# Multi-head attention with coherence gating, a field term and output mapping

A Trainium2 kernel in raw Bass, and a series of changes to it. Each change is traced through the code, then its result is given.

The kernel runs attention for four batches, with 16 heads taken in four groups per batch. Split projections go through DRAM scratch into the three-slot buffer `stack`, one half of the heads at a time. The tensor engine interleaves two score passes: S events, whose maxima go back into `stack` as extra rows, and T events twelve steps behind, whose exponentials weight the values. Apart from weighting the values, all other tensor work is a list of jobs in `ORDER`, placed, but for the three in `BEFORE`, by step in `JOB_STEPS` and, for the first batch, `FIRST_STEPS`; the first 14 rotate over four PSUM banks and the rest share `job_ps`, save the last batch's `out` jobs. Every order between engines and transfers is an explicit semaphore wait, with `job_filled` counting the jobs.

## The inputs

The reference program's inputs, by name, type and shape:

~~~text
x: float32 [4, 512, 256]
cond_256: float32 [4, 64]
L0_cond_Wqkv: float32 [768, 256]
L0_cond_bqkv: float32 [768]
L0_cond_Wout: float32 [256, 256]
L0_cond_bout: float32 [256]
L0_cond_Wc1: float32 [256, 320]
L0_cond_bc1: float32 [256]
L0_cond_Wc2: float32 [16, 256]
L0_cond_bc2: float32 [16]
L0_cond_We1: float32 [256, 64]
L0_cond_be1: float32 [256]
L0_cond_We2: float32 [256, 256]
L0_cond_be2: float32 [256]
L0_cond_ln_g: float32 [256]
L0_cond_ln_b: float32 [256]
L1_cond_q_right: float32 [4, 64]
L1_cond_spectral_gate: float32 [1, 1, 1, 64]
~~~

## The kernel

This version passes the check below. Parts that the changes do not touch are left out, as marked.

~~~python
from contextlib import ExitStack
import concourse.bass as bass
from concourse import mybir
ALU = mybir.AluOpType
ACT = mybir.ActivationFunctionType
AX_X = mybir.AxisListType.X
F32 = mybir.dt.float32
F32R = mybir.dt.float32r
P = 128
B, S, E = 4, 512, 256
H, HD, CD = 16, 16, 64
KT = E // P
IT = S // P
HG = 4
G = H // HG
GF = HG * HD
VW = 32
FI = 0.3 * 0.7
COH_EPS = 1e-8
LN_EPS = 1e-5
SCALE = float(HD) ** -0.5
PER_BATCH = G * IT * 2
STEPS = B * PER_BATCH
LEAD = 12
TERMS = 3
ROWS = TERMS * HD
HALF_SLOTS = 3
JOB_STEPS = {"q0": -20, "k0": -18, "q1": -6, "k1": -4, "v0": -2, "v1": 4, "coh0": 6, "coh1": 10, "z": 11, "zt": 13,
             "max0": 9, "max1": 17, "max2": 25, "max3": 33, "field": 27,
             "tok0": 24, "tok1": 32, "tok2": 40, "tok3": 48, "back0": 34, "back1": 50, "out0": 52, "out1": 54}
FIRST_STEPS = {"dk1": 0, "q0": 1, "k0": 2, "q1": 3, "k1": 4, "v0": 5, "v1": 6, "cond": 7, "norms": 7, "fpre": 8,
               "max0": 9, "coh0": 10, "coh1": 11, "z": 13, "zt": 15, "fpair": 16, "flog": 18}
BEFORE = ["dq0", "dk0", "dq1"]
EARLY = 14
LATE = ("q0", "q1", "k0", "k1", "out0", "out1")
def jobs_by_step():
    table = {}
    for b in range(B):
        steps = {**JOB_STEPS, **(FIRST_STEPS if b == 0 else {})}
        for name, step in steps.items():
            table.setdefault(PER_BATCH * b + step, []).append((name, b))
    return table
JOBS = jobs_by_step()
LAST_STEP = max(JOBS)
ORDER = [(name, 0) for name in BEFORE] + [job for n in range(LAST_STEP + 1) for job in JOBS.get(n, [])]
PLACE = {job: n for n, job in enumerate(ORDER)}
def weigh_at(n):
    k, odd = divmod(n - LEAD - 3, 2)
    return k if not odd and 0 <= k < STEPS // 2 else None
def events():
    order = []
    for n in range(STEPS + LEAD):
        if n < STEPS:
            order.append(("S", n))
        if n >= LEAD:
            order.append(("T", n - LEAD))
    return order
EVENTS = events()
SLOT = {event: n % 2 if n < LEAD else (n - LEAD + 2) % 3 for n, event in enumerate(EVENTS)}
AHEAD = {event: next((e for e in reversed(EVENTS[:n]) if SLOT[e] == SLOT[event]), None)
         for n, event in enumerate(EVENTS)}
def before_in_bank(job):
    n = PLACE[job]
    if n < EARLY:
        return ORDER[n - 4] if n >= 4 else None
    return ORDER[n - 1] if n > EARLY else last_early(0)
def last_early(bank):
    return ORDER[max(n for n in range(EARLY) if n % 4 == bank)]
ROW_BV, ROW_BOUT, ROW_Q, ROW_GATE, ROW_END = 0, 256, 512, 1024, 1088
# ... lines 70 to 72 left out
LEFT = [[(1, 0), (-1, 1), (-1, 2), (-1, 3)], [(1, 1), (1, 0), (-1, 3), (1, 2)],
        [(1, 2), (1, 3), (1, 0), (-1, 1)], [(1, 3), (-1, 2), (1, 1), (1, 0)]]
RIGHT = [[(1, 0), (1, 1), (1, 2), (1, 3)], [(-1, 1), (1, 0), (-1, 3), (1, 2)],
         [(-1, 2), (1, 3), (1, 0), (-1, 1)], [(-1, 3), (-1, 2), (1, 1), (1, 0)]]
def wait(eng, sem, value):
    if value > 0:
        eng.wait_ge(sem, value)
def slot_of(half):
    return half % HALF_SLOTS, half // HALF_SLOTS
def build(nc, x, xT, wdirT, wqkvT, wc1T, wc2T, we2T, woutT, w64, rows, small, cols, pe_table, identity, out):
    with ExitStack() as ctx:
        def sb(name, shape, dt=F32):
            return ctx.enter_context(nc.sbuf_tensor(name, shape, dt))
        def sem(name):
            return ctx.enter_context(nc.semaphore(name))
# ... lines 88 to 148 left out
        pair_ps = [ctx.enter_context(nc.psum_tensor(f"pair_ps{i}", [P, 2, S], F32)) for i in range(3)]
        o_ps = ctx.enter_context(nc.psum_tensor("o_ps", [P, S], F32))
        job_ps = ctx.enter_context(nc.psum_tensor("job_ps", [P, S], F32))
        scratch = nc.dram_tensor("qk_scratch", (2 * B, 4, P, S), F32, kind="Internal").ap()
        fa_rows = nc.dram_tensor("fa_rows", (B, S), F32, kind="Internal").ap()
        ld_dir, ld_col, ld_qk, ld_wv, ld_wc, ld_ident = map(
            sem, ("ld_dir", "ld_col", "ld_qk", "ld_wv", "ld_wc", "ld_ident"))
        ld_x, ld_w64, ld_row, ld_small, ld_we2, ld_wc2, ld_pe, ld_wo, ld_tok = map(
            sem, ("ld_x", "ld_w64", "ld_row", "ld_small", "ld_we2", "ld_wc2", "ld_pe", "ld_wo", "ld_tok"))
        ones_done, w_split = sem("ones_done"), sem("w_split")
        x_hi_done, x_lo_done = sem("x_hi_done"), sem("x_lo_done")
        job_filled = sem("job_filled")
        dir_hi_done, dir_lo_done = sem("dir_hi_done"), sem("dir_lo_done")
        q_hi_done, q_lo_done = sem("q_hi_done"), sem("q_lo_done")
        side_written = [sem(f"side_written{side}") for side in range(2)]
        stack_loaded = [[sem(f"stack_loaded{n}_{turn}") for turn in range(2)] for n in range(HALF_SLOTS)]
        s_filled, s_reduced, t_filled, exp_done = sem("s_filled"), sem("s_reduced"), sem("t_filled"), sem("exp_done")
        max_rows_done, max_loaded = sem("max_rows_done"), sem("max_loaded")
        av_done, o_raw_done = sem("av_done"), sem("o_raw_done")
        v_new_done, v_ready, v_blank = sem("v_new_done"), sem("v_ready"), sem("v_blank")
        v_step, v_sum_done = sem("v_step"), sem("v_sum_done")
        h_ready, ez_done, coh_done = sem("h_ready"), sem("ez_done"), sem("coh_done")
        norm_step, fvec_done, oT_ready = sem("norm_step"), sem("fvec_done"), sem("oT_ready")
        y_done, out_ready, out_stored, last_filled = (
            sem("y_done"), sem("out_ready"), sem("out_stored"), sem("last_filled"))
        pool_step, diag_done, norms_done = sem("pool_step"), sem("diag_done"), sem("norms_done")
        cond_done, fpre_done, bn_step, fpair_done, fpairT_done = (
            sem("cond_done"), sem("fpre_done"), sem("bn_step"), sem("fpair_done"), sem("fpairT_done"))
        fmax_done, fexp_done, frec_done, fatt_done, fa_written, fa_loaded, wf_done = map(
            sem, ("fmax_done", "fexp_done", "frec_done", "fatt_done", "fa_written", "fa_loaded", "wf_done"))
        def read_out(job):
# ... lines 180 to 191 left out
        def wait_job(eng, job):
            wait(eng, job_filled, PLACE[job] + 1)
        def bank(job):
            n = PLACE[job] % 4 if PLACE[job] < EARLY else 0
            return (job_ps[:, :], o_ps[:, :], pair_ps[2][:, 0, :], pair_ps[2][:, 1, :])[n]
        block = ctx.enter_context(nc.Block())
        @block.sync
        def _(sp):
# ... lines 200 to 215 left out
            def load_x(b):
                wait(sp, x_lo_done, b)
                if b == 1:
                    wait_job(sp, ("dk1", 0))
                sp.dma_start(x_raw[:, :, :], xT.rearrange("(k p) (b s) -> b p k s", p=P, b=B)[b]).then_inc(ld_x, 16)
            def load_tokens(b):
                wait(sp, y_done, b)
                sp.dma_start(x_tok[:, :, :], x.rearrange("b (i p) e -> b p i e", p=P)[b]).then_inc(ld_tok, 16)
            def write_qk(half):
                dst = scratch[half].rearrange("n p s -> p n s")
                for side in range(2):
                    wait(sp, q_hi_done, 2 * half + side + 1)
                    sp.dma_start(dst[:, 1 + side], qk_hi[:, side].bitcast(F32)).then_inc(side_written[side], 16)
                    wait(sp, q_lo_done, 2 * half + side + 1)
                    sp.dma_start(dst[:, 3 * side], qk_lo[:, side].bitcast(F32)).then_inc(side_written[side], 16)
            def read_stack(half):
                slot, turn = slot_of(half)
                for side in range(2):
                    sp.wait_ge(side_written[side], 32 * (half + 1))
                wait(sp, t_filled, 16 * (half - HALF_SLOTS + 1))
                first = 2 if half == 0 else 0
                if half < HALF_SLOTS:
                    sp.wait_ge(ones_done, 1)
                src = scratch[half].rearrange("n (r a h) s -> a r n h s", r=HD, a=2)
                for a in range(2):
                    for t, (q_part, k_part) in enumerate(((1, 3), (1, 2), (0, 2))):
                        dst = stack[64 * a + t * HD:64 * a + (t + 1) * HD, :, 4 * slot + first:4 * slot + 4, :]
                        loaded, before = stack_loaded[slot][(3 * a + t) % 2], (3 * a + t) // 2
                        if before:
                            sp.wait_ge(loaded, 16 * (3 * turn + before))
                        sp.dma_start(dst.bitcast(F32), src[a][:, q_part:k_part + 1:k_part - q_part, first:4, :]
                                     ).then_inc(loaded, 16)
            def load_field(b):
                wait(sp, oT_ready, KT * b)
                sp.wait_ge(fa_written, 16)
                sp.dma_start(fa_now[:, :], fa_rows[b:b + 1].to_broadcast([P, S])).then_inc(fa_loaded, 16)
            def store(b):
                for half in range(2):
                    sp.wait_ge(out_ready, 2 * b + half + 1)
                    sp.dma_start(out.rearrange("b (i p) e -> b p i e", p=P)[b][:, 2 * half:2 * half + 2, :],
                                 y[:, 2 * half:2 * half + 2, :]).then_inc(out_stored, 16)
            load_x(1)
            write_qk(0)
            read_stack(0)
            write_qk(1)
            read_stack(1)
            for b in range(B):
# ... lines 263 to 265 left out
                if b == 0:
                    load_tokens(0)
                    sp.dma_start(wo[:, :, :], woutT.rearrange("(k p) n -> p k n", p=P)).then_inc(ld_wo, 16)
                    sp.wait_ge(fatt_done, 1)
                    sp.dma_start(fa_rows, fexp[:, :]).then_inc(fa_written, 16)
                if b:
                    store(b - 1)
                load_field(b)
                if b + 2 < B:
                    load_x(b + 2)
                if b + 1 < B:
                    write_qk(2 * b + 3)
                    read_stack(2 * b + 3)
                    load_tokens(b + 1)
            store(B - 1)
            sp.wait_ge(out_stored, 32 * B)
        @block.gpsimd
        def _(pool):
            count = [0]
            def chain(ins):
                ins.then_inc(pool_step, 1)
                count[0] += 1
                pool.wait_ge(pool_step, count[0])
            def split_weights(n, c0, c1, loaded):
                pool.wait_ge(loaded, 16)
                nc.gpsimd.tensor_copy(w_hi[:, :, c0:c1], w_raw[:, :, c0:c1]).then_inc(w_split, 1)
                pool.wait_ge(w_split, 2 * n + 1)
                nc.gpsimd.tensor_tensor(w_lo[:, :, c0:c1], w_raw[:, :, c0:c1], w_hi[:, :, c0:c1].bitcast(F32),
                                        ALU.subtract).then_inc(w_split, 1)
            def x_low(b):
                pool.wait_ge(x_hi_done, b + 1)
                nc.gpsimd.tensor_tensor(x_lo[:, b % 2], x_raw[:, :, :], x_hi[:, b % 2].bitcast(F32),
                                        ALU.subtract).then_inc(x_lo_done, 1)
            def sum_values(b):
                pool.wait_ge(v_new_done, 2 * (b + 1))
                wait(pool, fvec_done, b)
                nc.gpsimd.tensor_tensor(v_sum[:, :, :], v_new[:, 0:2], v_new[:, 2:4], ALU.add).then_inc(v_step, 1)
                pool.wait_ge(v_step, 2 * b + 1)
                nc.gpsimd.tensor_tensor(v_sum[:, 0], v_sum[:, 0], v_sum[:, 1], ALU.add).then_inc(v_step, 1)
                pool.wait_ge(v_step, 2 * b + 2)
                nc.gpsimd.tensor_tensor(v_sum[:, 0], v_sum[:, 0], bv4[:, :], ALU.add).then_inc(v_sum_done, 1)
            def values(b, g):
                pool.wait_ge(v_new_done, 2 * (b + 1))
                wait(pool, av_done, IT * (G * (b - 1) + g + 1) if b else 0)
                src = v_new[:, :, g * GF:(g + 1) * GF].rearrange("p i (h d) -> p i h d", h=HG)
                bias = row[:, ROW_BV + g * GF:ROW_BV + (g + 1) * GF].rearrange("p (h d) -> p h d", h=HG)
                nc.gpsimd.tensor_tensor(vals[:, :, g * HG:(g + 1) * HG, 0:HD], src,
                                        bias.unsqueeze(1).to_broadcast([P, IT, HG, HD]), ALU.add).then_inc(v_ready, 1)
            chain(nc.gpsimd.memset(n_half[:, :], -0.5))
            chain(nc.gpsimd.memset(n_ones[:, :], 1.0))
            nc.gpsimd.memset(vals[:, :, :, :], 0.0).then_inc(v_blank, 1)
            pool.wait_ge(v_blank, 1)
            nc.gpsimd.memset(vals[:, :, :, HD:HD + 1], 1.0).then_inc(v_blank, 1)
            pool.wait_ge(v_blank, 2)
            split_weights(0, 0, 2 * E, ld_qk)
            split_weights(1, 2 * E, 3 * E, ld_wv)
            split_weights(2, 3 * E, 4 * E, ld_wc)
            pool.wait_ge(ld_w64, 16)
            q_T = c64[:, W64_COND:W64_END].rearrange("d (n c) -> d n c", n=2)
            chain(nc.gpsimd.tensor_tensor(n_sq[:, :, :], q_T, q_T, ALU.mult))
# ... lines 326 to 328 left out
            chain(nc.gpsimd.tensor_tensor(n_ss[:, :], n_ss[:, :], n_half[:, :], ALU.pow))
            pool.wait_ge(ld_ident, 16)
            nc.gpsimd.tensor_tensor(n_diag[:, :, :], ident[0:CD, 0:CD].unsqueeze(1).to_broadcast([CD, 2, CD]),
                                    n_ss[:, :].unsqueeze(2).to_broadcast([CD, 2, CD]), ALU.mult).then_inc(diag_done, 1)
            pool.wait_ge(ld_col, 16)
            chain(nc.gpsimd.tensor_scalar(nbc2[:, :], col[:, COL_BC2:COL_BC2 + 1], -1.0, None, ALU.mult))
            pool.wait_ge(ld_row, 16)
            chain(nc.gpsimd.tensor_scalar(bv4[:, :], row[:, ROW_BV:ROW_BV + E], 4.0, None, ALU.mult))
            x_low(1)
            for g in range(G):
                values(0, g)
            sum_values(0)
            pool.wait_ge(bn_step, 2)
            chain(nc.gpsimd.tensor_scalar(fstat[:, 2:3], fstat[:, 1:2], LN_EPS, None, ALU.add))
            chain(nc.gpsimd.tensor_tensor(fstat[:, 4:5], fstat[:, 2:3], n_half[0:B, 0:1], ALU.pow))
            pool.wait_ge(fpre_done, 1)
            chain(nc.gpsimd.tensor_scalar(fld[:, 1, :], fld[:, 0, :], fstat[:, 0:1], fstat[:, 4:5],
                                          ALU.subtract, ALU.mult))
            chain(nc.gpsimd.tensor_tensor(fld[:, 2, :], fld[:, 1, :], srow[:, SMALL_G:SMALL_G + E], ALU.mult))
            chain(nc.gpsimd.tensor_tensor(fld[:, 1, :], fld[:, 2, :], srow[:, SMALL_B:SMALL_B + E], ALU.add))
            pairs = fld[:, 1, :].rearrange("b (n two) -> b n two", two=2)
            nc.gpsimd.tensor_tensor(fpair[:, :], pairs[:, :, 0], pairs[:, :, 1], ALU.add).then_inc(fpair_done, 1)
            q_in = row[:, ROW_Q:ROW_Q + 2 * E].rearrange("p (n c d) -> p n c d", n=2, c=4)
            pool.wait_ge(norms_done, 1)
            chain(nc.gpsimd.tensor_tensor(q_ss[:, 1, :], q_ss[:, 1, :], row[:, ROW_GATE:ROW_GATE + CD], ALU.mult))
            for n in range(2):
                chain(nc.gpsimd.tensor_tensor(q_all[:, 0, n, :, :], q_in[:, n],
                                              q_ss[:, n, :].unsqueeze(1).to_broadcast([P, 4, CD]), ALU.mult))
            chain(nc.gpsimd.tensor_scalar(q_all[:, 1, :, :, :], q_all[:, 0, :, :, :], -1.0, None, ALU.mult))
            pool.wait_ge(w_split, 6)
            for c in range(4):
                for k in range(4):
                    s, n = LEFT[c][k]
                    nc.gpsimd.tensor_copy(left[:, k, c, :], q_all[:, (1 - s) // 2, 0, n, :]).then_inc(pool_step, 1)
                    s, n = RIGHT[k][c]
                    nc.gpsimd.tensor_copy(right[:, k, c, :], q_all[:, (1 - s) // 2, 1, n, :]).then_inc(pool_step, 1)
                    count[0] += 2
            pool.wait_ge(frec_done, 1)
            nc.gpsimd.tensor_scalar(fexp[:, :], fexp[:, :], fstat[:, 7:8], FI, ALU.mult,
                                    ALU.mult).then_inc(fatt_done, 1)
            pool.wait_ge(pool_step, count[0])
            for k in range(4):
                dst = amap if k == 0 else prod
                chain(nc.gpsimd.tensor_tensor(
                    dst[:, :, :, :], left[:, k].unsqueeze(2).to_broadcast([P, 4, 4, CD]),
                    right[:, k].unsqueeze(1).to_broadcast([P, 4, 4, CD]), ALU.mult))
                if k:
                    chain(nc.gpsimd.tensor_tensor(amap[:, :, :, :], amap[:, :, :, :], prod[:, :, :, :], ALU.add))
            diagonal = amap[:, :, :, :].rearrange("p c k d -> p (c k) d")[:, 0:16:5, :]
            chain(nc.gpsimd.tensor_scalar(diagonal, diagonal, 1.0, None, ALU.add))
            def apply_map(dst, tmp, src, n):
                d4 = dst.rearrange("p i (c d) -> p i c d", c=4)
                t4 = tmp.rearrange("p i (c d) -> p i c d", c=4)
                s4 = src.rearrange("p i (c d) -> p i c d", c=4)
                for k in range(4):
                    yield (d4 if k == 0 else t4, amap[:, :, k].unsqueeze(1).to_broadcast([P, n, 4, CD]),
                           s4[:, :, k].unsqueeze(2).to_broadcast([P, n, 4, CD]))
            tmp = prod[:, :, :, :].rearrange("p a b d -> p a (b d)")
            pool.wait_ge(ld_wo, 16)
            for k, (dst, a, s) in enumerate(apply_map(wf[:, :, :], tmp[:, 0:KT], wo[:, :, :], KT)):
                chain(nc.gpsimd.tensor_tensor(dst, a, s, ALU.mult))
                if k in (1, 2):
                    chain(nc.gpsimd.tensor_tensor(wf[:, :, :], wf[:, :, :], tmp[:, 0:KT], ALU.add))
            nc.gpsimd.tensor_tensor(wf[:, :, :], wf[:, :, :], tmp[:, 0:KT], ALU.add).then_inc(wf_done, 1)
            pool.wait_ge(wf_done, 1)
            def y_map(b):
                pool.wait_ge(ld_tok, 16 * (b + 1))
                chain(nc.gpsimd.tensor_tensor(x_tok[:, :, :], x_tok[:, :, :],
                                              row[:, ROW_BOUT:ROW_BOUT + E].unsqueeze(1).to_broadcast([P, IT, E]),
                                              ALU.add))
                wait(pool, out_stored, 32 * b)
                for k, (dst, a, s) in enumerate(apply_map(y[:, :, :], tmp, x_tok[:, :, :], IT)):
                    chain(nc.gpsimd.tensor_tensor(dst, a, s, ALU.mult))
                    if k in (1, 2):
                        chain(nc.gpsimd.tensor_tensor(y[:, :, :], y[:, :, :], tmp, ALU.add))
                nc.gpsimd.tensor_tensor(y[:, :, :], y[:, :, :], tmp, ALU.add).then_inc(y_done, 1)
            y_map(0)
            for b in range(1, B):
# ... lines 407 to 414 left out
        def _(act):
            def exponentials(t):
                act.wait_ge(t_filled, t + 1)
                if t % 2 == 0:
                    wait(act, av_done, t // 2 - 1)
                ps = pair_ps[SLOT["T", t]]
                nc.scalar.activation(probs[:, t % 4, :, :], ps[:, :, :], ACT.Exp, scale=SCALE).then_inc(exp_done, 1)
            def x_high(b):
                act.wait_ge(ld_x, 16 * (b + 1))
                if b >= 2:
                    wait_job(act, ("coh1", b - 2))
                nc.scalar.activation(x_hi[:, b % 2], x_raw[:, :, :], ACT.Copy).then_inc(x_hi_done, 1)
            def direct_high(job):
                wait_job(act, job)
                side, pair = "qk".index(job[0][1]), int(job[0][2])
                m = COL_PART + 2 * pair + side
                wait(act, dir_lo_done, 2 * pair + side - 1)
                nc.scalar.activation(dir_part[:, side, :], bank(job), ACT.Identity, bias=col[:, m:m + 1],
                                     scale=col[:, COL_MASK + side:COL_MASK + side + 1]).then_inc(dir_hi_done, 1)
            def qk_high(job):
                name, b = job
                side, half = "qk".index(name[0]), int(name[1])
                wait_job(act, job)
                wait(act, side_written[side], 32 * (2 * b + half))
                m = COL_BQK + 2 * side + half
                nc.scalar.activation(qk_hi[:, side, :], bank(job), ACT.Identity,
                                     bias=col[:, m:m + 1]).then_inc(q_hi_done, 1)
            def values(job):
                name, b = job
                half = int(name[1])
                wait_job(act, job)
                wait(act, v_ready, G * b)
                wait(act, v_sum_done, b)
                nc.scalar.activation(v_new[:, 2 * half:2 * half + 2, :],
                                     bank(job).rearrange("p (i e) -> p i e", i=2), ACT.Copy).then_inc(v_new_done, 1)
            def max_row(job):
                name, b = job
                g = int(name[3])
                slot, _ = slot_of(2 * b + g // 2)
                wait_job(act, job)
                wait(act, max_loaded, 16 * (G * b + g))
                nc.scalar.activation(max_rows[:, :], bank(job)[0:16, 0:P], ACT.Copy).then_inc(max_rows_done, 1)
                act.wait_ge(max_rows_done, G * b + g + 1)
                first = 4 * slot + 2 * (g % 2)
                dst = stack[ROWS:64 + ROWS + 1:64, 0, first:first + 2, :].bitcast(F32)
                act.dma_start(dst.rearrange("a h (i p) -> a (h i) p", p=P),
                              max_rows[:, :].bitcast(F32)).then_inc(max_loaded, 16)
            def hidden(job):
                name, b = job
                blk = int(name[3])
                wait_job(act, job)
                if b:
                    wait_job(act, ("z", b - 1))
                nc.scalar.activation(hT[:, blk, :], bank(job), ACT.Tanh,
                                     bias=percond[:, blk, b:b + 1]).then_inc(h_ready, 1)
            def logit_exp(job):
                b = job[1]
                wait_job(act, job)
                if b:
                    wait_job(act, ("zt", b - 1))
                else:
                    act.wait_ge(pool_step, 8)
                nc.scalar.activation(ez[:, :], bank(job)[:, 0:P], ACT.Exp, scale=-1.0,
                                     bias=nbc2[:, 0:1]).then_inc(ez_done, 1)
            def attention_out(gg):
                act.wait_ge(av_done, IT * (gg + 1))
                if gg:
                    wait_job(act, (f"tok{(gg - 1) % G}", (gg - 1) // G))
                nc.scalar.activation(o_raw[:, :], o_ps[:, :], ACT.Copy).then_inc(o_raw_done, 1)
            def condition(job):
                wait_job(act, job)
                for blk in range(KT):
                    nc.scalar.activation(percond[:, blk, :], bank(job)[:, blk * B:(blk + 1) * B], ACT.Identity,
                                         bias=col[:, COL_BC1 + blk:COL_BC1 + blk + 1]).then_inc(cond_done, 1)
                    nc.scalar.activation(hE[:, blk, :], bank(job)[:, (KT + blk) * B:(KT + blk + 1) * B], ACT.Relu,
                                         bias=col[:, COL_BE1 + blk:COL_BE1 + blk + 1]).then_inc(cond_done, 1)
            def field_logits(job):
                wait_job(act, job)
                act.wait_ge(fmax_done, 1)
                nc.scalar.activation(fexp[:, :], bank(job)[0:B, :], ACT.Exp, bias=fstat[:, 5:6],
                                     accum_out=fstat[:, 6:7]).then_inc(fexp_done, 1)
            def evacuate(job):
                kind = job[0].rstrip("0123")
# ... lines 498 to 515 left out
                elif kind == "fpre":
                    wait_job(act, job)
                    act.wait_ge(bn_step, 1)
                    nc.scalar.activation(fld[:, 0, :], bank(job)[0:B, 0:E], ACT.Copy).then_inc(fpre_done, 1)
                elif kind == "fpair":
# ... lines 521 to 541 left out
        def _(dve):
            def reduce_scores(u):
                dve.wait_ge(s_filled, u + 1)
                gg, pair, i = u // 8, u % 8 // IT, u % IT
                if u % 8 == 0 and gg >= 2:
                    wait_job(dve, (f"max{(gg - 2) % G}", (gg - 2) // G))
                nc.vector.tensor_reduce(maxima[:, gg % 2, :, pair, i], pair_ps[SLOT["S", u]][:, :, :], AX_X,
                                        ALU.max, negate=True).then_inc(s_reduced, 1)
            def direct_low(job):
                side, pair = "qk".index(job[0][1]), int(job[0][2])
                dve.wait_ge(dir_hi_done, 2 * pair + side + 1)
                m = COL_DIR + 2 * pair + side
                nc.vector.scalar_tensor_tensor(out=stack[:, side, pair, :], in0=bank(job), scalar=col[:, m:m + 1],
                                               in1=dir_part[:, side, :].bitcast(F32), op0=ALU.add,
                                               op1=ALU.subtract).then_inc(dir_lo_done, 1)
            def qk_low(job):
                name, b = job
                side, half = "qk".index(name[0]), int(name[1])
                dve.wait_ge(q_hi_done, 4 * b + 2 * half + side + 1)
                m = COL_BQK + 2 * side + half
                nc.vector.scalar_tensor_tensor(out=qk_lo[:, side, :], in0=bank(job), scalar=col[:, m:m + 1],
                                               in1=qk_hi[:, side, :].bitcast(F32),
                                               op0=ALU.add, op1=ALU.subtract).then_inc(q_lo_done, 1)
            def coherence(job):
                b = job[1]
                wait_job(dve, job)
                nc.vector.tensor_scalar(coh[:, b % 2], bank(job)[:, 0:P].rearrange("p (i w) -> p i w", i=IT)[:, :, 0:H],
                                        COH_EPS / (1.0 - FI), (1.0 + COH_EPS) / (1.0 - FI),
                                        ALU.mult, ALU.add).then_inc(coh_done, 1)
            def normalise(job):
                name, b = job
                g = int(name[3])
                wait_job(dve, job)
                t4 = bank(job).rearrange("p (i h w) -> p i h w", i=IT, h=HG)
                dve.wait_ge(coh_done, b + 1)
                nc.vector.tensor_tensor(den[:, :, :], t4[:, :, :, HD],
                                        coh[:, b % 2, :, g * HG:(g + 1) * HG], ALU.mult).then_inc(norm_step, 1)
                dve.wait_ge(norm_step, 3 * (G * b + g) + 1)
                nc.vector.reciprocal(rden[:, :, :], den[:, :, :]).then_inc(norm_step, 1)
                dve.wait_ge(norm_step, 3 * (G * b + g) + 2)
                if b and g % 2 == 0:
                    wait_job(dve, (f"back{g // 2}", b - 1))
                nc.vector.tensor_tensor(
                    o_tok[:, :, g * GF:(g + 1) * GF].rearrange("p i (h d) -> p i h d", h=HG),
                    t4[:, :, :, 0:HD], rden[:, :, :].unsqueeze(3).to_broadcast([P, IT, HG, HD]),
                    ALU.mult).then_inc(norm_step, 1)
            def attention_back(job):
                name, b = job
                blk = int(name[4])
                wait_job(dve, job)
                dve.wait_ge(fvec_done, b + 1)
                dve.wait_ge(fa_loaded, 16 * (b + 1))
                if b:
                    wait_job(dve, ("out1", b - 1))
                nc.vector.scalar_tensor_tensor(out=oT[:, blk, :], in0=fa_now[:, :], scalar=fvec[:, blk:blk + 1],
                                               in1=bank(job), op0=ALU.mult, op1=ALU.add).then_inc(oT_ready, 1)
            def output(job):
                name, b = job
                half = int(name[3])
                if b == B - 1:
                    dve.wait_ge(last_filled, half + 1)
                    ps = pair_ps[0][:, half, :]
                else:
                    wait_job(dve, job)
                    ps = bank(job)
                dve.wait_ge(y_done, b + 1)
                nc.vector.tensor_tensor(
                    y[:, 2 * half:2 * half + 2, :], ps.rearrange("p (i e) -> p i e", i=2),
                    y[:, 2 * half:2 * half + 2, :], ALU.add).then_inc(out_ready, 1)
            def evacuate(job):
                kind = job[0].rstrip("0123")
                if kind in ("dq", "dk"):
                    direct_low(job)
                elif kind in ("q", "k"):
                    qk_low(job)
                elif kind == "zt":
                    coherence(job)
                elif kind == "tok":
                    normalise(job)
                elif kind == "back":
                    attention_back(job)
                elif kind == "out":
                    output(job)
                elif kind == "field":
                    wait_job(dve, job)
                    nc.vector.tensor_copy(fvec[:, :], bank(job)[:, 0:KT]).then_inc(fvec_done, 1)
                elif kind == "fpre":
                    wait_job(dve, job)
                    nc.vector.bn_stats(fbn[:, :], bank(job)[0:B, 0:E]).then_inc(bn_step, 1)
                    dve.wait_ge(bn_step, 1)
                    nc.vector.bn_aggr(fstat[:, 0:2], fbn[:, :]).then_inc(bn_step, 1)
                elif kind == "flog":
                    wait_job(dve, job)
                    nc.vector.tensor_reduce(fstat[:, 5:6], bank(job)[0:B, :], AX_X, ALU.max,
                                            negate=True).then_inc(fmax_done, 1)
                    dve.wait_ge(fexp_done, 1)
                    nc.vector.reciprocal(fstat[:, 7:8], fstat[:, 6:7]).then_inc(frec_done, 1)
            nc.vector.memset(stack[:, 1, 2:, :].bitcast(F32), 1.0).then_inc(ones_done, 1)
            dve.wait_ge(x_hi_done, 1)
            nc.vector.tensor_tensor(x_lo[:, 0], x_raw[:, :, :], x_hi[:, 0].bitcast(F32),
                                    ALU.subtract).then_inc(x_lo_done, 1)
            dve.wait_ge(ld_col, 16)
            for name in ("dq0", "dk0"):
                direct_low((name, 0))
            for n in range(LAST_STEP + 2):
                if n < STEPS:
# ... lines 648 to 657 left out
        def _(pe):
            def claim(job):
                if before_in_bank(job):
                    wait(pe, *read_out(before_in_bank(job)))
            def split_product(out_ap, stat, mov):
                for n, (k, a, c) in enumerate(((0, 0, 0), (1, 0, 0), (0, 1, 0), (1, 1, 0), (0, 0, 1), (1, 0, 1))):
                    ins = nc.tensor.matmul(out_ap, stat(a, k), mov(c, k), start=(n == 0), stop=(n == 3 * KT - 1))
                return ins
            w = (w_hi, w_lo)
            xs = (x_hi, x_lo)
            def direct(job):
                claim(job)
                pair = int(job[0][2])
                c0 = 256 * pair + (P if job[0][1] == "k" else 0)
                pe.wait_ge(ld_dir, 16 * (pair + 1))
                for k in range(KT):
                    ins = nc.tensor.matmul(bank(job), w_dir[:, k, c0:c0 + P], x_raw[:, k, :],
                                           start=(k == 0), stop=(k == KT - 1))
                ins.then_inc(job_filled, 1)
# ... lines 677 to 693 left out
            def logits(job):
                claim(job)
                b = job[1]
                pe.wait_ge(h_ready, KT * (b + 1))
                pe.wait_ge(ld_wc2, 16)
                for k in range(KT):
                    for i in range(IT):
                        ins = nc.tensor.matmul(bank(job)[i * VW:(i + 1) * VW, 0:P], wc2[:, k, :],
                                               hT[:, k, i * P:(i + 1) * P], start=(k == 0), stop=(k == KT - 1))
                ins.then_inc(job_filled, 1)
            def logits_back(job):
                claim(job)
                pe.wait_ge(ez_done, job[1] + 1)
                nc.tensor.transpose(bank(job)[:, 0:P], ez[:, :], ident[:, :]).then_inc(job_filled, 1)
            def maxima_rows(job):
                claim(job)
                gg = G * job[1] + int(job[0][3])
                pe.wait_ge(s_reduced, 8 * (gg + 1))
                pe.wait_ge(ld_ident, 16)
                nc.tensor.transpose(bank(job)[0:16, 0:P], maxima[:, gg % 2].rearrange("p a h i -> p (a h i)"),
                                    ident[:, :]).then_inc(job_filled, 1)
            def field_out(job):
                claim(job)
                pe.wait_ge(v_sum_done, job[1] + 1)
                for blk in range(KT):
                    ins = nc.tensor.matmul(bank(job)[:, blk:blk + 1], v_sum[:, 0, blk * P:(blk + 1) * P],
                                           vals[:, 0, 0, HD:HD + 1], start=True, stop=True)
                ins.then_inc(job_filled, 1)
            def by_tokens(job):
                claim(job)
                pe.wait_ge(o_raw_done, G * job[1] + int(job[0][3]) + 1)
                for i in range(IT):
                    ins = nc.tensor.transpose(bank(job)[:, i * P:(i + 1) * P], o_raw[:, i * P:(i + 1) * P], ident[:, :])
                ins.then_inc(job_filled, 1)
            def by_features(job):
                claim(job)
                blk = int(job[0][4])
                pe.wait_ge(norm_step, 3 * (G * job[1] + 2 * blk + 2))
                for i in range(IT):
                    ins = nc.tensor.transpose(bank(job)[:, i * P:(i + 1) * P], o_tok[:, i, blk * P:(blk + 1) * P],
                                              ident[:, :])
                ins.then_inc(job_filled, 1)
            def output(job):
                half, b = int(job[0][3]), job[1]
                pe.wait_ge(wf_done, 1)
                pe.wait_ge(oT_ready, KT * (b + 1))
                if b == B - 1:
                    ps, done = pair_ps[0][:, half, :], last_filled
                    pe.wait_ge(exp_done, STEPS)
                else:
                    claim(job)
                    ps, done = bank(job), job_filled
                for tile in range(2):
                    i = 2 * half + tile
                    for k in range(KT):
                        ins = nc.tensor.matmul(ps[:, tile * E:(tile + 1) * E], oT[:, k, i * P:(i + 1) * P], wf[:, k, :],
                                               start=(k == 0), stop=(k == KT - 1))
                ins.then_inc(done, 1)
            def condition(job):
                claim(job)
                pe.wait_ge(ld_w64, 16)
                for n, c0 in enumerate((W64_C1, W64_C1 + P, W64_E1, W64_E1 + P)):
                    ins = nc.tensor.matmul(bank(job)[:, n * B:(n + 1) * B], c64[:, c0:c0 + P],
                                           c64[:, W64_COND:W64_COND + B], start=True, stop=True)
                ins.then_inc(job_filled, 1)
            def field_pre(job):
                claim(job)
                pe.wait_ge(cond_done, 4)
                pe.wait_ge(ld_we2, 16)
                pe.wait_ge(ld_small, 16)
                for k in range(KT):
                    nc.tensor.matmul(bank(job)[0:B, 0:E], hE[:, k, :], we2[:, k, :], start=(k == 0), stop=False)
                pe.wait_ge(pool_step, 2)
                nc.tensor.matmul(bank(job)[0:B, 0:E], n_ones[0:1, 0:B], srow[0:1, SMALL_BE2:SMALL_BE2 + E],
                                 start=False, stop=True).then_inc(job_filled, 1)
# ... lines 769 to 807 left out
            def slot_free(event):
                if AHEAD[event]:
                    kind, n = AHEAD[event]
                    pe.wait_ge(s_reduced if kind == "S" else exp_done, n + 1)
                elif SLOT[event] == 2:
                    for n in (2, 3):
                        pe.wait_ge(*read_out(last_early(n)))
            def scores_for_max(u):
                gg, pair, i = u // 8, u % 8 // IT, u % IT
                slot, turn = slot_of(gg // 2)
                p = 4 * slot + 2 * (gg % 2) + pair
                if gg == 0:
                    if i == 0:
                        pe.wait_ge(dir_lo_done, 2 * (pair + 1))
                elif u % 16 == 0 or u == 8:
                    for n in range(2):
                        pe.wait_ge(stack_loaded[slot][n], 48 * (turn + 1))
                slot_free(("S", u))
                for a in range(2):
                    ins = nc.tensor.matmul(pair_ps[SLOT["S", u]][:, a, :],
                                           stack[64 * a:64 * a + ROWS, 0, p, i * P:(i + 1) * P],
                                           stack[64 * a:64 * a + ROWS, 1, p, :], start=True, stop=True)
                ins.then_inc(s_filled, 1)
            def scores(t):
                gg, j, pair = t // 8, t % 8 // 2, t % 2
                slot, _ = slot_of(gg // 2)
                p = 4 * slot + 2 * (gg % 2) + pair
                if t % 8 == 0:
                    pe.wait_ge(max_loaded, 16 * (gg + 1))
                slot_free(("T", t))
                for a in range(2):
                    ins = nc.tensor.matmul(pair_ps[SLOT["T", t]][:, a, :],
                                           stack[64 * a:64 * a + ROWS + 1, 1, p, j * P:(j + 1) * P],
                                           stack[64 * a:64 * a + ROWS + 1, 0, p, :], start=True, stop=True)
                ins.then_inc(t_filled, 1)
# ... lines 843 to 868 left out
def kernel(x, cond_256, L0_cond_Wqkv, L0_cond_bqkv, L0_cond_Wout, L0_cond_bout, L0_cond_Wc1, L0_cond_bc1,
# ... lines 870 to 880 left out
    def by_pair(a, spare):
        sides = a[:2 * E].reshape(2, H // 2, 2, HD, -1)
        out = np.zeros((2, 2, 2, 64, a.reshape(a.shape[0], -1).shape[1]), np.float32)
        for pair in range(2):
            for side in range(2):
                for t in range(TERMS):
                    out[pair, side, :, t * HD:(t + 1) * HD] = sides[side, pair]
                if side == 1:
                    out[pair, side, :, ROWS] = spare
        return out.reshape(4 * P, -1)
# ... lines 891 to 913 left out
    aps = [nc.dram_tensor(name, a.shape, F32, kind="ExternalInput").ap() for name, a in arrays.items()]
    out = nc.dram_tensor("out", (B, S, E), F32, kind="ExternalOutput").ap()
# ... lines 916 to 918 left out
~~~

## The check

Each version is built for the chip and then run in the instruction-level simulator with its race detector on. The run must end, and the outputs must be finite and agree with the reference within bounds. A version can fail by a data race (a PSUM bank conflict among them), a semaphore race, a deadlock, NaN or inf, wrong values, a read of memory that it has not written, or a refusal by the build. The simulator fills memory that was never written with NaN and refuses most reads of bytes that still belong to an earlier tile.

## Change 1, to the kernel above

~~~diff
--- before.py
+++ after.py
@@ -161,7 +161,7 @@
         dir_hi_done, dir_lo_done = sem("dir_hi_done"), sem("dir_lo_done")
         q_hi_done, q_lo_done = sem("q_hi_done"), sem("q_lo_done")
         side_written = [sem(f"side_written{side}") for side in range(2)]
-        stack_loaded = [[sem(f"stack_loaded{n}_{turn}") for turn in range(2)] for n in range(HALF_SLOTS)]
+        stack_loaded = [sem(f"stack_loaded{n}") for n in range(HALF_SLOTS)]
         s_filled, s_reduced, t_filled, exp_done = sem("s_filled"), sem("s_reduced"), sem("t_filled"), sem("exp_done")
         max_rows_done, max_loaded = sem("max_rows_done"), sem("max_loaded")
         av_done, o_raw_done = sem("av_done"), sem("o_raw_done")
@@ -240,11 +240,8 @@
                 for a in range(2):
                     for t, (q_part, k_part) in enumerate(((1, 3), (1, 2), (0, 2))):
                         dst = stack[64 * a + t * HD:64 * a + (t + 1) * HD, :, 4 * slot + first:4 * slot + 4, :]
-                        loaded, before = stack_loaded[slot][(3 * a + t) % 2], (3 * a + t) // 2
-                        if before:
-                            sp.wait_ge(loaded, 16 * (3 * turn + before))
                         sp.dma_start(dst.bitcast(F32), src[a][:, q_part:k_part + 1:k_part - q_part, first:4, :]
-                                     ).then_inc(loaded, 16)
+                                     ).then_inc(stack_loaded[slot], 16)
             def load_field(b):
                 wait(sp, oT_ready, KT * b)
                 sp.wait_ge(fa_written, 16)
@@ -820,8 +817,7 @@
                     if i == 0:
                         pe.wait_ge(dir_lo_done, 2 * (pair + 1))
                 elif u % 16 == 0 or u == 8:
-                    for n in range(2):
-                        pe.wait_ge(stack_loaded[slot][n], 48 * (turn + 1))
+                    pe.wait_ge(stack_loaded[slot], 96 * (turn + 1))
                 slot_free(("S", u))
                 for a in range(2):
                     ins = nc.tensor.matmul(pair_ps[SLOT["S", u]][:, a, :],
~~~

The change replaces the two alternating semaphores of each stack slot with one `stack_loaded[slot]`, drops the waits between the six transfers in `read_stack`, and has `scores_for_max` wait for 96 per turn. Two things are to be checked: whether `96 * (turn + 1)` is reached only once all six transfers have landed, and whether no later half's transfer into that slot increments the semaphore before that wait has passed.

`read_stack` issues six transfers per half, two values of `a` by three of `t`, and each ends in `.then_inc(stack_loaded[slot], 16)`. `slot_of` sends halves 0, 3 and 6 to slot 0 with turns 0, 1 and 2, so the transfers through one turn are worth 6 * 16 * (turn + 1) = `96 * (turn + 1)`. The Trainium skill's page "DMA: Bandwidth & Descriptors" states that only a DMA's full 16 means its data has landed, so one missing increment leaves the count short. The six write separate blocks of 16 rows from `64 * a + t * HD` and need no order among themselves.

The next user of the slot is half + 3. Its `read_stack` first waits on `t_filled` for 16 * (half + 1), whose last T event is 16 * half + 15. `events()` lists S event n ahead of T event n, and `scores_for_max` waits at u = 16 * half, or at u = 8 for half 0, on that same tensor queue. That count therefore cannot be reached before the `stack_loaded` wait has passed, and no later increment can help to meet it.

Verdict: it passes the check.

Result: the version passed the check.

## Change 2, on top of change 1

~~~diff
--- before.py
+++ after.py
@@ -240,6 +240,7 @@
                 for a in range(2):
                     for t, (q_part, k_part) in enumerate(((1, 3), (1, 2), (0, 2))):
                         dst = stack[64 * a + t * HD:64 * a + (t + 1) * HD, :, 4 * slot + first:4 * slot + 4, :]
+                        wait(sp, stack_loaded[slot], 16 * (6 * turn + 3 * a + t - 1) if 3 * a + t > 1 else 0)
                         sp.dma_start(dst.bitcast(F32), src[a][:, q_part:k_part + 1:k_part - q_part, first:4, :]
                                      ).then_inc(stack_loaded[slot], 16)
             def load_field(b):
~~~

The change adds, from the third of the six transfers in `read_stack` on, a wait on `stack_loaded[slot]` that is meant to leave at most one earlier transfer outstanding. Two things are to be checked: whether each awaited value can be reached only by completion of the transfers it is meant to cover, and whether the `6 * turn` base agrees with the increments that earlier halves leave on that slot's semaphore.

In `read_stack(0)` the transfers with `3 * a + t` equal to 0 and 1 are issued with no wait between them, and both add 16 to `stack_loaded[0]`. Ahead of the third, a = 0 and t = 2, the wait is for 16 * (6 * 0 + 2 - 1) = 16. Two transfers worth 32 are then in flight. The Trainium skill's page "DMA: Bandwidth & Descriptors" says that completion is not FIFO per issuing engine, and that two DMAs in flight on one semaphore fill each other's count. The 16 can come from the first transfer, from the second, or from a part of each, so the wait does not establish which one landed.

Each earlier half on the slot leaves 6 * 16 = 96, and turns 1 and 2 start behind the `t_filled` wait, so the base `6 * turn` agrees. The fault arises before that matters, at turn 0.

No data depends on these waits: the six destinations are disjoint and the tensor engine still waits for `96 * (turn + 1)`. A chip would compute the same values, but the check's rule against a semaphore race is broken.

Verdict: it fails with a semaphore race.

Result: the version failed with a semaphore race.

~~~text
SemaphoreRace: SP (I-82) waits for semaphore $126 stack_loaded0 >= 16, which can be met by SP (I-79) (incremented it to 16) and also by SP (I-80) (incremented it to 32): on hardware the wait may pass after either.
~~~

## Change 3, on top of change 1

~~~diff
--- before.py
+++ after.py
@@ -25,9 +25,9 @@
 TERMS = 3
 ROWS = TERMS * HD
 HALF_SLOTS = 3
-JOB_STEPS = {"q0": -20, "k0": -18, "q1": -6, "k1": -4, "v0": -2, "v1": 4, "coh0": 6, "coh1": 10, "z": 11, "zt": 13,
-             "max0": 9, "max1": 17, "max2": 25, "max3": 33, "field": 27,
-             "tok0": 24, "tok1": 32, "tok2": 40, "tok3": 48, "back0": 34, "back1": 50, "out0": 52, "out1": 54}
+JOB_STEPS = {"max0": 9, "max1": 17, "max2": 25, "max3": 33,
+             "q0": -19, "k0": -17, "q1": -5, "k1": -3, "v0": -1, "v1": 5, "coh0": 7, "coh1": 9, "z": 11, "zt": 13, "field": 25,
+             "tok0": 23, "tok1": 31, "tok2": 39, "tok3": 47, "back0": 33, "back1": 49, "out0": 51, "out1": 53}
 FIRST_STEPS = {"dk1": 0, "q0": 1, "k0": 2, "q1": 3, "k1": 4, "v0": 5, "v1": 6, "cond": 7, "norms": 7, "fpre": 8,
                "max0": 9, "coh0": 10, "coh1": 11, "z": 13, "zt": 15, "fpair": 16, "flog": 18}
 BEFORE = ["dq0", "dk0", "dq1"]
@@ -232,6 +232,7 @@
                 slot, turn = slot_of(half)
                 for side in range(2):
                     sp.wait_ge(side_written[side], 32 * (half + 1))
+                wait(sp, max_loaded, 16 * max(2 * half - 2, half))
                 wait(sp, t_filled, 16 * (half - HALF_SLOTS + 1))
                 first = 2 if half == 0 else 0
                 if half < HALF_SLOTS:
@@ -272,6 +273,9 @@
                     load_x(b + 2)
                 if b + 1 < B:
                     write_qk(2 * b + 3)
+                if b:
+                    store(b - 1)
+                if b + 1 < B:
                     read_stack(2 * b + 3)
                     load_tokens(b + 1)
             store(B - 1)
@@ -360,9 +364,6 @@
                     s, n = RIGHT[k][c]
                     nc.gpsimd.tensor_copy(right[:, k, c, :], q_all[:, (1 - s) // 2, 1, n, :]).then_inc(pool_step, 1)
                     count[0] += 2
-            pool.wait_ge(frec_done, 1)
-            nc.gpsimd.tensor_scalar(fexp[:, :], fexp[:, :], fstat[:, 7:8], FI, ALU.mult,
-                                    ALU.mult).then_inc(fatt_done, 1)
             pool.wait_ge(pool_step, count[0])
             for k in range(4):
                 dst = amap if k == 0 else prod
@@ -373,6 +374,9 @@
                     chain(nc.gpsimd.tensor_tensor(amap[:, :, :, :], amap[:, :, :, :], prod[:, :, :, :], ALU.add))
             diagonal = amap[:, :, :, :].rearrange("p c k d -> p (c k) d")[:, 0:16:5, :]
             chain(nc.gpsimd.tensor_scalar(diagonal, diagonal, 1.0, None, ALU.add))
+            pool.wait_ge(frec_done, 1)
+            nc.gpsimd.tensor_scalar(fexp[:, :], fexp[:, :], fstat[:, 7:8], FI, ALU.mult,
+                                    ALU.mult).then_inc(fatt_done, 1)
             def apply_map(dst, tmp, src, n):
                 d4 = dst.rearrange("p i (c d) -> p i c d", c=4)
                 t4 = tmp.rearrange("p i (c d) -> p i c d", c=4)
~~~

The change moves `JOB_STEPS` entries, adds a `max_loaded` wait to `read_stack`, adds a `store(b - 1)` call after `write_qk(2 * b + 3)`, and scales `fexp` after the `amap` products. Two things are to be checked: whether each `max_loaded` value is reachable without work queued behind that wait, and whether `y_map(b)`'s `out_stored` wait covers every transfer that reads the previous batch's `y`.

The `max` jobs stay at step 8 * gg + 9. `read_stack(2 * b + 3)` waits for 4 * b + 4 groups, the last at step 32 * b + 33. Behind it, `load_tokens(b + 1)` serves `out0` of batch b + 1 at step 32 * b + 83, and `load_field(b + 1)` serves `back0` at 32 * b + 65. Both lie later, so neither closes a circle with this wait.

At b = 1 the sync queue issues `store(0)`, `load_field(1)`, `load_x(3)`, `write_qk(5)` and then `store(0)` again. The first call's two transfers bring `out_stored` to 32. That meets the wait in `y_map(1)`, whose tokens were requested at the end of b = 0, so it may overwrite `y` up to the add that increments `y_done`. The second `store(0)` waits only for `out_ready` 1 and 2, both already met. Its half 0 transfer reads `y` unordered against those writes and can put batch 1's mapped tokens into batch 0 of `out`.

The repeated call also raises `out_stored` to 64, which `y_map(2)` awaits, without any `store(1)`. That fault comes later, since `load_tokens(2)` is queued behind the second `store(0)`.

Verdict: it fails with a data race.

Result: the version failed with a data race.

~~~text
RaceCondition: Single-core race (core 0)
READ(y) without proper synchronization with prior op WRITE(y) which is Pool instruction #113, but this READ is only synchronized with Pool instructions through #104. The current op is SDMA packets on HWDGE queue of SP (qSPDynamicHW) engines 0,1,2,3,4,5,6,7,8,9,10,11,12,13,14,15 (#77 on engine 0).
Prior Instruction I-464 :  PL TensorTensor wait:S[pool_step]>=78 out=[dt.float32@y_set:[[1024, 128], [1, 1024]]] in=[dt.float32@y_set:[[1024, 128], [1, 1024]], dt.float32@prod_set:[[1024, 128], [1, 1024]]] op=AluOpType.add  update:S[y_done]++1
[cut]
~~~
